# A change to a kernel

A Trainium2 kernel in raw Bass. Each change is traced through the code before it is run; then its result is given, and at the end why.

## The inputs

From the reference program:

~~~python
kernel_name = 'mk_gnn_ffn_d2_gnn_r16_4bb171'
~~~

The reference program's inputs, by name, type and shape:

~~~text
x: float32 [6250, 256]
src: int32 [100000]
dst: int32 [100000]
edge_attr_4: float32 [100000, 4]
edge_weight: float32 [100000]
L0_gnn_W1: float32 [256, 512]
L0_gnn_b1: float32 [512]
L0_gnn_W2: float32 [512, 256]
L0_gnn_b2: float32 [256]
L0_ffn_router_w: float32 [8, 256]
L0_ffn_w1: float32 [8, 256, 256]
L0_ffn_b1: float32 [8, 256]
L0_ffn_w2: float32 [8, 256, 256]
L0_ffn_b2: float32 [8, 256]
L1_gnn_mlp_w: float32 [5, 512, 256]
L1_gnn_mlp_b: float32 [5, 256]
L1_gnn_ew1: float32 [5, 1, 128]
L1_gnn_ew2: float32 [5, 3, 128]
L1_gnn_bn_g: float32 [5, 256]
L1_gnn_bn_b: float32 [5, 256]
L1_ffn_W_gat: float32 [256, 16]
L1_ffn_att_src: float32 [4, 4]
L1_ffn_att_dst: float32 [4, 4]
L1_ffn_b_gat: float32 [16]
L1_ffn_ln_gamma: float32 [16]
L1_ffn_ln_beta: float32 [16]
L1_ffn_W1: float32 [4, 256, 512]
L1_ffn_b1: float32 [4, 512]
L1_ffn_W2: float32 [4, 512, 256]
L1_ffn_b2: float32 [4, 256]
L1_ffn_edge_index: int32 [2, 65536]
~~~

## The kernel

This version passes the check below. Parts that the changes do not touch are left out, as marked.

~~~python
from contextlib import ExitStack
import concourse.bass as bass
from concourse import mybir
F32 = mybir.dt.float32
I32 = mybir.dt.int32
BF16 = mybir.dt.bfloat16
ALU = mybir.AluOpType
ACT = mybir.ActivationFunctionType
AX = mybir.AxisListType
ds = bass.ds
P = 128
N, D = 6250, 256
NT = -(-N // P)
NP = NT * P
FB = D // P
# ... lines 16 to 19 left out
GT = 7
NG = NT // GT
GW = GT * P
HW = GW // 2
U = 4
S = 4
SU = S * U
AHEAD = SU - U
V = 8
LAYERS = 5
HEADS, XD = 4, 4
# ... lines 31 to 35 left out
START = 1
# ... lines 37 to 46 left out
    def __init__(self, eng, sem, base=0):
        self.eng, self.sem, self.n = eng, sem, base
    def __call__(self, ins, wait=True):
# ... lines 50 to 53 left out
def hold(eng):
    eng.nop(nofuse=True)
# ... lines 56 to 60 left out
    def sb(self, name, shape, dt=F32):
        return self.ctx.enter_context(self.nc.sbuf_tensor(f"{self.name}_{name}", shape, dt))[:]
    def ps(self, name, shape):
        return self.ctx.enter_context(self.nc.psum_tensor(f"{self.name}_{name}", shape, F32))[:]
    def sem(self, name, dma=False, pool_dma=False):
        handle = self.nc.alloc_semaphore(f"{self.name}_{name}")
        if not pool_dma:
            self.sems.append(handle)
        if not (dma or pool_dma):
            self.nc.sync.sem_inc(handle, START)
        return handle
class Sort:
    def __init__(self, sp, sh, parts, T, nchunks, key, rec, row, cw):
        self.sh, self.parts, self.T, self.nchunks = sh, parts, T, nchunks
# ... lines 75 to 83 left out
        self.after = sp.sb("after", [NT, nchunks])
        self.sums = sp.ps("sums", [P, 512])
        self.earlier, self.all = self.sums[:, 0:NT], self.sums[:, 64:64 + NT]
# ... lines 87 to 89 left out
        self.link, self.summed, self.turned = sp.sem("link"), sp.sem("summed"), sp.sem("turned")
        self.after_done, self.winsum, self.rows_done = sp.sem("after_done"), sp.sem("winsum"), sp.sem("rows_done")
    def dve(self, nc, dve):
        sh, parts = self.sh, self.parts
        link = Chain(dve, self.link)
# ... lines 95 to 100 left out
        before = link.n
# ... lines 102 to 112 left out
        link = Chain(dve, self.link, before + NT)
# ... lines 114 to 120 left out
        before = link.n
        def placed(w, n):
            done = before + w * 3
# ... lines 124 to 141 left out
        link = Chain(dve, self.link, before + NT * 3)
# ... lines 143 to 159 left out
    def pe(self, nc, pe):
        sh, parts = self.sh, self.parts
# ... lines 162 to 174 left out
        self.parts, self.T, self.row, self.rec, self.table, self.words = parts, T, row, rec, table, words
# ... lines 176 to 213 left out
class Gather:
    def __init__(self, sp, nchunks, edges, words, table, width, tracked=True, place=True):
# ... lines 216 to 218 left out
        self.rows = [sp.sb(f"rows{s}", [P, U, width]) for s in range(S)] if place else None
        self.ready = [sp.sem(f"ready{s}") for s in range(S)]
        self.here = [sp.sem(f"here{s}", pool_dma=True) for s in range(S)]
        self.used = sp.sem("used") if tracked else None
    def act_set(self, nc, act, it, i, s):
        act.wait_ge(self.used, START + it * SU + s * U)
        nodes = self.edges[:, ds(i * SU + s * U, U), 0].bitcast(I32)
        nc.scalar.copy(self.idx[s], nodes).then_inc(self.ready[s], 1)
    def pool_set(self, nc, pool, it, s):
        pool.wait_ge(self.ready[s], START + it + 1)
        hold(pool)
        for u in range(U):
            nc.gpsimd.indirect_dma_start(
                out=self.rows[s][:, u, :], out_offset=None, in_=self.table,
                in_offset=bass.IndirectOffsetOnAxis(ap=self.idx[s][:, u:u + 1], axis=0)).then_inc(self.here[s], 16)
class Aggregate:
    def __init__(self, sp, sh, g, edges, cw, agg, weighted, agge=None, place=True):
        self.sh, self.g, self.edges, self.cw, self.agg, self.weighted, self.agge = sh, g, edges, cw, agg, weighted, agge
# ... lines 237 to 243 left out
    def dve(self, nc, dve, it0, edge_terms):
        turns = self.g.turns
        def turn(i, last):
# ... lines 247 to 256 left out
    def _matrices(self, nc, dve, it, i, s, edge_terms):
        dve.wait_ge(self.g.used, START + it * SU + s * U)
# ... lines 259 to 267 left out
        if edge_terms:
            dve.wait_ge(self.g.here[s], it * (16 * U) + 16 * U)
# ... lines 270 to 272 left out
    def _sums(self, nc, dve, it, i, s, edge_terms):
        for u, w in enumerate(windows_of(nc, mybir.EngineType.DVE, self.cw, i * SU + s * U, U)):
            dve.wait_ge(self.g.used, START + it * SU + (s * U + u + 1 + AHEAD))
            dve.wait_ge(self.added[(u - 1) % U], START + it * S + s + (u > 0))
# ... lines 277 to 279 left out
            if edge_terms:
                dve.wait_ge(self.edge_added, START + it * SU + (s * U + u + U))
                te = self.agge[:, ds(w * P, P)]
                nc.vector.tensor_tensor(te, te, self.bank[u][0:4, D:D + P], ALU.add).then_inc(self.edge_added, 1)
    def pe_set(self, nc, pe, it, s, edge_terms):
        pe.wait_ge(self.hot_ready, START + it * S + (s + 1))
        pe.wait_ge(self.g.here[s], it * (16 * U) + 16 * U)
        for u in range(U):
            pe.wait_ge(self.added[u], START + it * S + s)
            if edge_terms:
                pe.wait_ge(self.edge_added, START + it * SU + (s * U + u + 1))
# ... lines 291 to 297 left out
def group_rows(table, g):
    return table[ds(g * GW, GW), :].rearrange("(t p) d -> p t d", p=P)
class Ffn:
    def __init__(self, sp, sh, tok, E, HB, w1, b1, w2, b2, func, share, base, out):
        self.sh, self.tok, self.E, self.HB, self.func, self.share = sh, tok, E, HB, func, share
# ... lines 303 to 311 left out
        self.loaded, self.pre_done = sp.sem("loaded", dma=True), sp.sem("pre_done")
# ... lines 313 to 315 left out
        self.base_here, self.link, self.stored = sp.sem("base_here", dma=True), sp.sem("link"), sp.sem("stored")
# ... lines 317 to 326 left out
    def sp(self, nc, sp):
        def group(g):
            sp.wait_ge(self.stored, START + g * 16)
            hold(sp)
            sp.dma_start(self.acc, group_rows(self.base, g)).then_inc(self.base_here, 16)
            for j in range(4):
                sp.wait_ge(self.y_used[j], START + (g + 1) * (self.E * len(range(j, GT, 4))))
                hold(sp)
        with sp.Fori(0, NG - 1) as g:
            group(g)
            sp.dma_start(group_rows(self.out, g), self.acc).then_inc(self.stored, 16)
        group(NG - 1)
        rows = self.out.shape[0] - (NG - 1) * GW
        whole, rest = rows // P, rows % P
        at = (NG - 1) * GW
        sp.dma_start(self.out[at:at + whole * P, :].rearrange("(t p) d -> p t d", p=P),
                     self.acc[:, 0:whole, :]).then_inc(self.stored, 16)
        if rest:
            sp.dma_start(self.out[at + whole * P:at + rows, :], self.acc[0:rest, whole, :]).then_inc(self.stored, 16)
        sp.wait_ge(self.stored, START + NG * 16 + (16 if rest else 0))
    def pe(self, nc, pe):
        E, HB = self.E, self.HB
# ... lines 349 to 389 left out
    def dve(self, nc, dve):
        E = self.E
        dve.wait_ge(self.loaded, self.LOADS)
        hold(dve)
        with dve.Fori(0, NG) as g:
            dve.wait_ge(self.base_here, (g + 1) * 16)
            for e in range(E):
                for s in range(GT):
# ... lines 398 to 402 left out
                    nc.vector.scalar_tensor_tensor(a, self.b2[:, e, :], share, a, ALU.mult,
                                                   ALU.add).then_inc(self.link, 1)
                    dve.wait_ge(self.link, START + (g * E + e) * GT + s + 1)
                    dve.wait_ge(self.y_done, START + (g * E + e + self.nh) * GT + s + 1)
                    nc.vector.scalar_tensor_tensor(a, self.y[j][:, 0:D], share, a, ALU.mult,
# ... lines 408 to 417 stand in the diff
            self.turn = [sp.ps(f"turn{j}", [P, 512]) for j in range(4)]
        self.here, self.link, self.stored = sp.sem("here", dma=True), sp.sem("link"), sp.sem("stored")
        self.var_done, self.root_done = sp.sem("var_done"), sp.sem("root_done")
        self.turned, self.xn_done, self.out_done = sp.sem("turned"), sp.sem("xn_done"), sp.sem("out_done")
        self.stores = (normed is not None) + (both is not None) + (summed is not None)
        if tok is not None:
            self.slot = sp.sb("slot", [P, GT, D])
            self.copied = [sp.sem(f"copied{j}") for j in range(2)]
            self.slotted = sp.sem("slotted")
        if head is not None:
            self.M = head_out.shape[2]
            self.prod = sp.ps("prod", [P, 512])
            self.head_done, self.head_used = sp.sem("head_done"), sp.sem("head_used")
        if add is not None:
            self.raw = sp.sb("raw", [P, FB, GW])
# ... lines 433 to 472 stand in the diff
                ins = nc.vector.bn_aggr(self.mv[:, t, :], self.stats[:, t, :])
            link(ins)
# ... lines 475 to 489 stand in the diff
                dve.wait_ge(self.head_done, START + (g + 1) * GT)
# ... lines 491 to 496 stand in the diff
        with pe.Fori(0, NG) as g:
            if self.add is not None:
                pe.wait_ge(self.applied, START + g + 1)
                for t in range(GT):
                    j = t % 2
                    pe.wait_ge(self.added[j], START + g * (4 - j) + t // 2)
                    for f in range(FB):
                        ins = nc.tensor.transpose(self.turn[j][:, f * P:(f + 1) * P],
                                                  self.raw[:, f, t * P:(t + 1) * P], self.sh.ident)
# ... lines 506 to 514 left out
            for t in range(GT):
# ... lines 516 to 521 left out
                ins.then_inc(self.turned, 1)
# ... lines 523 to 526 left out
    def act(self, nc, act):
        with act.Fori(0, NG) as g:
# ... lines 529 to 536 left out
            for t in range(GT if self.tok is not None else 0):
                j = t % 2
                act.wait_ge(self.turned, START + g * GT + t + 1)
                if self.head is not None:
                    act.wait_ge(self.head_done, START + g * GT)
                    nc.scalar.copy(self.slot[:, t, :], self.turn[2 + j][:, 0:D]).then_inc(self.slotted, 1)
                nc.scalar.copy(self.tok[:, :, ds((g * GT + t) * P, P)],
                               self.turn[2 + j][:, 0:D].rearrange("p (f n) -> p f n", f=FB)).then_inc(self.copied[j], 1)
class Degree:
    COLS = 16
    def __init__(self, sp, sh, win, place, out):
        self.sh, self.win, self.place, self.out = sh, win, place, out
# ... lines 549 to 555 left out
        self.made, self.link = sp.sem("made"), sp.sem("link")
        self.counted = sp.sem("counted")
        self.some_done, self.root_done = sp.sem("some_done"), sp.sem("root_done")
        self.dinv_done, self.turned = sp.sem("dinv_done"), sp.sem("turned")
        self.stored = sp.sem("stored", dma=True)
    def dve(self, nc, dve):
        sh, n = self.sh, self.COLS
# ... lines 563 to 574 left out
        link = Chain(dve, self.link)
# ... lines 576 to 579 left out
        nc.vector.tensor_tensor(self.dinv, self.dinv, self.low, ALU.mult).then_inc(self.dinv_done, 1)
        dve.wait_ge(self.turned, START + 1)
        link(nc.vector.tensor_copy(sh.dinv_col, self.col))
    def pe(self, nc, pe):
# ... lines 584 to 597 left out
        nc.tensor.transpose(self.col, self.dinv, self.sh.ident[0:NT, 0:NT]).then_inc(self.turned, 1)
# ... lines 599 to 601 left out
    def sp(self, nc, sp):
        sp.wait_ge(self.dinv_done, START + 1)
        sp.dma_start(self.out, self.dinv).then_inc(self.stored, 16)
        sp.wait_ge(self.stored, 16)
class Layers:
    TILES = NP // HW
    LAST = N - (NP // HW - 1) * HW
    def __init__(self, sp, sh, scat, edges, cw, table, mlp_w, mlp_b, ew1, ew2, bn_g, bn_b):
        self.sh, self.scat, self.d, self.table = sh, scat, (mlp_w, mlp_b, ew1, ew2, bn_g, bn_b), table
# ... lines 611 to 613 left out
        both = FB * GW
        place = sp.sb("place", [P, S * U * TW])
        self.g.rows = [place[:, s * U * TW:(s + 1) * U * TW].rearrange("p (u w) -> p u w", u=U) for s in range(S)]
# ... lines 617 to 621 left out
        self.rows = hots[:, 0:GT * TW].rearrange("p (t w) -> p t w", t=GT)
        self.w, self.ew = sp.sb("w", [P, 2 * FB, D]), sp.sb("ew", [4, D])
        self.b, self.bn_g, self.bn_b = (sp.sb(n, [P, LAYERS * FB]) for n in ("b", "bn_g", "bn_b"))
        self.stats, self.mv = sp.sb("stats", [P, FB, self.TILES, 6]), sp.sb("mv", [P, FB, 2])
        self.rstd, self.part = sp.sb("rstd", [P, FB]), sp.sb("part", [P, FB])
        self.turn = [sp.ps(f"turn{j}", [P, 512]) for j in range(2)]
        self.edge = sp.ps("edge", [P, 2, 512])
        self.link, self.var_done, self.root_done = sp.sem("link"), sp.sem("var_done"), sp.sem("root_done")
        self.loaded, self.w_here = sp.sem("loaded", dma=True), sp.sem("w_here", dma=True)
        self.normed, self.back = sp.sem("normed"), sp.sem("back")
        self.turned = sp.sem("turned")
        self.row_done = [sp.sem(f"row_done{j}") for j in range(2)]
        self.stored, self.zeroed = [sp.sem(f"stored{n}") for n in range(2)], sp.sem("zeroed")
# ... lines 635 to 641 left out
    def groups(self, eng, group):
        with eng.Fori(0, NG // 2) as i:
            for j in range(2):
                group(i * 2 + j, j)
        group(NG - 1, 0)
    def sp(self, nc, sp):
        mlp_w, mlp_b, ew1, ew2, bn_g, bn_b = self.d
        for to, src in ((self.b, mlp_b), (self.bn_g, bn_g), (self.bn_b, bn_b)):
            sp.dma_start(to, src.rearrange("l (f p) -> p (l f)", p=P),
                         allow_slow_non_contiguous=True).then_inc(self.loaded, 16)
        def layer(l, first):
# ... lines 653 to 656 left out
            sp.dma_start(self.ew[0:3, P:D], ew2[ds(l, 1)].rearrange("l k d -> (l k) d")).then_inc(self.w_here, 16)
            with sp.Fori(0, NG) as g:
                it = l * NG + g
                for n, (t0, t1) in enumerate(self.PARTS):
# ... lines 661 to 663 left out
                    sp.dma_start(group_rows(self.table, g)[:, t0:t1, :],
                                 self.rows[:, t0:t1, :]).then_inc(self.stored[n], 16)
        self.each(sp, layer)
    PARTS = ((0, GT // 2 + 1), (GT // 2 + 1, GT))
    def act(self, nc, act):
        sh = self.sh
        act.wait_ge(self.loaded, 48)
        nc.scalar.sem_inc(self.relu_done, 1)
        def layer(l, first):
            act.wait_ge(self.bn_ready, START + l + 1)
            hold(act)
            def group(g, j):
                it = l * NG + g
                func = ACT.Identity if first else ACT.Relu
                act.wait_ge(self.turned, START + it * GT)
                hold(act)
                for f in range(FB):
                    ins = nc.scalar.activation(self.slot[j][:, f, :], sh.h[:, f, ds(g * GW, GW)], func,
                                               bias=sh.shift[:, f:f + 1], scale=sh.scale[:, f:f + 1])
                ins.then_inc(self.normed, 1)
                if not first:
                    for f in range(FB):
                        here = sh.h[:, f, ds(g * GW, GW)]
                        ins = nc.scalar.activation(here, here, func, bias=sh.shift[:, f:f + 1],
                                                   scale=sh.scale[:, f:f + 1])
                    ins.then_inc(self.back, 1)
# ... lines 690 to 704 left out
    def pool(self, nc, pool):
        def layer(l, first):
# ... lines 707 to 712 left out
            for n in range(2):
                pool.wait_ge(self.stored[n], START + (l + 1) * (NG * 16))
# ... lines 715 to 722 left out
    def pe(self, nc, pe):
        sh = self.sh
        nc.tensor.sem_inc(self.g.used, AHEAD)
        nc.tensor.sem_inc(self.a.edge_added, U)
        nc.tensor.sem_inc(self.turned, GT)
        nc.tensor.sem_inc(self.mixed, 1)
        def layer(l, first):
            def group(g, j):
                it = l * NG + g
                pe.wait_ge(self.normed, START + it + 1)
                for t in range(GT):
                    b = t % 2
                    pe.wait_ge(self.row_done[b], START + it * (4 - b) + t // 2)
                    for f in range(FB):
                        ins = nc.tensor.transpose(self.turn[b][:, f * P:(f + 1) * P],
                                                  self.slot[j][:, f, t * P:(t + 1) * P], sh.ident)
                    ins.then_inc(self.turned, 1)
# ... lines 740 to 749 left out
            else:
                pe.wait_ge(self.back, START + l * NG)
# ... lines 752 to 781 left out
    def dve(self, nc, dve):
        sh = self.sh
# ... lines 784 to 789 left out
        before = link0.n
        def layer(l, first):
            with dve.Fori(0, NG) as g:
                it = l * NG + g
                for n, (t0, t1) in enumerate(self.PARTS):
                    dve.wait_ge(self.stored[n], START + it * 16)
                    nc.vector.tensor_copy(self.rows[:, t0:t1, D:TW], sh.dinv_col[:, ds(g * GT + t0, t1 - t0)].rearrange(
                        "p (t o) -> p t o", o=1).to_broadcast([P, t1 - t0, TW - D]))
                    for t in range(t0, t1):
                        dve.wait_ge(self.turned, START + it * GT + (t + 1 + GT))
                        nc.vector.tensor_scalar(self.rows[:, t, 0:D], self.turn[t % 2][:, 0:D],
                                                sh.dinv_col[:, ds(g * GT + t, 1)], None,
                                                ALU.mult).then_inc(self.row_done[t % 2], 1)
            dve.wait_ge(self.zeroed, START + l + 2)
            for n in range(2):
                dve.wait_ge(self.stored[n], START + (l + 1) * (NG * 16))
# ... lines 806 to 842 left out
            nc.vector.tensor_scalar(self.rstd, self.mv[:, :, 1], BN_EPS, None, ALU.add).then_inc(self.var_done, 1)
# ... lines 844 to 847 left out
            nc.vector.tensor_tensor(sh.shift, self.bn_b[:, ds(l * FB, FB)], self.part,
                                    ALU.subtract).then_inc(self.bn_ready, 1)
# ... lines 850 to 858 left out
class Shares:
# ... lines 860 to 864 left out
    def dve(self, nc, dve, link):
        E = self.E
        wide = lambda x: x.rearrange("p (t o) -> p t o", o=1).to_broadcast([P, NT, E])
        link(nc.vector.tensor_reduce(self.most, self.v, AX.X, ALU.max))
        nc.vector.tensor_tensor(self.ex, self.v, wide(self.most), ALU.subtract).then_inc(self.low_done, 1)
# ... lines 870 to 883 left out
class Attention:
    def __init__(self, sp, sh, h16, table, edges, cw, share, d):
        self.sh, self.h16, self.table, self.edges, self.cw, self.d = sh, h16, table, edges, cw, d
# ... lines 887 to 889 left out
        self.all = sh.agg.rearrange("p f n -> p (f n)")[:, 0:NC2 * AW].rearrange("p (c w) -> p c w", w=AW)
# ... lines 891 to 893 left out
        self.node = sp.sb("node", [P, NT, 2 * HEADS])
        self.top, self.low = sp.sb("top", [P, NT, HEADS]), sp.sb("low", [P, NT, HEADS])
        self.sums = sp.sb("sums", [P, NT, AW])
        self.cold = [sp.sb(f"cold{s}", [P, U, P], BF16) for s in range(S)]
        self.off = sp.sb("off", [P, HEADS, P], BF16)
        self.diag = [sp.sb(f"diag{s}", [P, U, HEADS, P]) for s in range(S)]
        self.hot, self.turned = ([d.rearrange("p u a n -> p (u a n)").bitcast(BF16)[:, h * V * P:(h + 1) * V * P].rearrange(
# ... lines 901 to 906 stand in the diff
        self.node3 = sp.sb("node3", [P, NT, 3, 2 * HEADS], BF16)
        self.banks = [sp.ps(f"banks{h}", [P, U, 512]) for h in range(2)]
        self.pt, self.pn = self.banks[0][:, 0, :].bitcast(BF16), [self.banks[0][:, 2 + h, :] for h in range(2)]
        self.pd = [self.banks[1][:, h, :] for h in range(2)]
        self.loaded, self.stored = sp.sem("loaded", dma=True), sp.sem("stored", dma=True)
        names = ("link", "rows_ready", "kept", "diag_done", "cold_ready", "maxed", "hot2", "turn_done", "turn_kept",
                 "nodes_done", "z_done", "ex_done", "split", "pay_done", "paid", "summed")
        (self.link, self.rows_ready, self.kept, self.diag_done, self.cold_ready, self.maxed, self.hot2, self.turn_done,
         self.turn_kept, self.nodes_done, self.z_done, self.ex_done, self.split, self.pay_done, self.paid,
         self.summed) = (sp.sem(n) for n in names)
# ... lines 917 to 920 left out
    def sp(self, nc, sp):
        for n, src in enumerate(self.d):
            sp.dma_start(self.att[:, n, :], src.partition_broadcast(P)).then_inc(self.loaded, 16)
        sp.wait_ge(self.rows_ready, START + 1)
        hold(sp)
        sp.dma_start(self.table.rearrange("(t p) w -> p t w", p=P), self.row).then_inc(self.stored, 16)
    def pool(self, nc, pool):
        pool.wait_ge(self.stored, 16)
        hold(pool)
        with pool.Fori(0, self.turns) as i:
            for s in range(S):
                self.g.pool_set(nc, pool, i, s)
    def act(self, nc, act):
        sh = self.sh
        nodes = lambda c: self.edges[:, ds(c, U), 0].bitcast(I32)
        for s in range(S):
            nc.scalar.copy(self.g.idx[s], nodes(s * U)).then_inc(self.g.ready[s], 1)
        with act.Fori(0, self.turns) as i:
# ... lines 939 to 958 stand in the diff
        keep_turned(0, 0)
        self.steps(act, step)
        act.wait_ge(self.var_done, START + 1)
        nc.scalar.activation(self.top[:, :, 0], self.top[:, :, 0], ACT.Sqrt).then_inc(self.root_done, 1)
        self.gate.act(nc, act)
    def steps(self, eng, step):
        with eng.Fori(0, self.pairs - 1) as i:
# ... lines 966 to 968 left out
            step(self.pairs * 2 - 2 + h, h, h == 1)
    def pe(self, nc, pe):
        sh = self.sh
        nc.tensor.sem_inc(self.spread, S)
        with pe.Fori(0, self.turns) as i:
# ... lines 974 to 979 stand in the diff
                    nc.tensor.matmul(bank, sh.ones, self.diag[s][:, u].rearrange("p a n -> p (a n)"), start=True,
                                     stop=False)
                    ins = nc.tensor.matmul(bank, self.cold[s][:, u, :], self.off.rearrange("p a n -> p (a n)"),
                                           start=False, stop=True)
                ins.then_inc(self.spread, 1)
        def look_up(k, h):
            pe.wait_ge(self.hot2, START + k + 1)
            pe.wait_ge(self.turn_kept, START + k)
            for u in range(V):
                ins = nc.tensor.transpose(self.pt[:, u * P:(u + 1) * P], self.hot[h][:, u, :], self.ident)
            ins.then_inc(self.turn_done, 1)
            windows = windows_of(nc, mybir.EngineType.PE, self.cw, k * V, V)
# ... lines 992 to 1001 stand in the diff
            for u in range(V):
                for q in range(3):
                    ins = nc.tensor.matmul(self.pd[h][:, u * 32:u * 32 + AW], self.hot[h][:, u, :],
                                           self.pay3[h][:, q, u, :], start=(q == 0), stop=(q == 2))
            ins.then_inc(self.paid, 1)
        def step(k, h, last):
            if not last:
                look_up(k + 1, 1 - h)
            pay(k, h)
        pe.wait_ge(self.reduced, START + self.turns * S + 2)
        look_up(0, 0)
        self.steps(pe, step)
    def dve(self, nc, dve):
        sh = self.sh
        link = Chain(dve, self.link)
# ... lines 1017 to 1019 left out
        for n, to in ((0, self.row[:, :, 0:HEADS]), (1, self.node[:, :, 0:HEADS])):
            link(nc.vector.tensor_tensor(self.prod, self.h16, across(n), ALU.mult))
            link(nc.vector.tensor_reduce(to, by_head(self.prod), AX.X, ALU.add))
        nc.vector.tensor_copy(self.row[:, :, HEADS:AW], self.h16).then_inc(self.rows_ready, 1)
        for a in range(HEADS):
            link(nc.vector.tensor_scalar(self.off[:, a, :], sh.ident, -BIG, None, ALU.mult))
        link(nc.vector.memset(self.top, -3e38))
        link(nc.vector.memset(self.sums, 0.0))
        nc.vector.sem_inc(self.reduced, 2)
        def matrices(k, c, s):
            dve.wait_ge(self.spread, START + k + 1)
            hold(dve)
            for u in range(U):
# ... lines 1033 to 1038 stand in the diff
                if not (last and s == S - 1):
                    matrices(k + 1, c + U, (s + 1) % S)
                red = self.red[s % 2]
# ... lines 1042 to 1047 stand in the diff
                    dve.wait_ge(self.maxed, START + c + u)
# ... lines 1049 to 1054 stand in the diff
        dve.wait_ge(self.maxed, START + NC2)
        link(nc.vector.tensor_tensor(self.top, self.top, self.node[:, :, 0:HEADS], ALU.add))
        link(nc.vector.tensor_scalar(self.low, self.top, 0.2, None, ALU.mult))
        link(nc.vector.tensor_tensor(self.node[:, :, HEADS:2 * HEADS], self.top, self.low, ALU.max))
        node_rest = self.prod[:, :, 0:2 * HEADS]
        link(nc.vector.tensor_copy(self.ident, sh.ident))
        link(nc.vector.tensor_copy(self.node3[:, :, 0, :], self.node))
        link(nc.vector.tensor_tensor(node_rest, self.node, self.node3[:, :, 0, :], ALU.subtract))
        link(nc.vector.tensor_copy(self.node3[:, :, 1, :], node_rest))
        link(nc.vector.tensor_tensor(self.node3[:, :, 2, :], node_rest, self.node3[:, :, 1, :], ALU.subtract))
        dve.wait_ge(self.kept, START + NC2 // U)
# ... lines 1066 to 1074 left out
        def cut(k, h, part):
# ... lines 1076 to 1079 left out
            elif part == 1:
                nc.vector.tensor_tensor(rest, pay, pay3[:, 0], ALU.subtract).then_inc(self.split, 1)
            elif part == 2:
                nc.vector.tensor_copy(pay3[:, 1], rest).then_inc(self.split, 1)
            else:
                nc.vector.tensor_tensor(pay3[:, 2], rest, pay3[:, 1], ALU.subtract).then_inc(self.pay_done, 1)
        def add(k, h, last=False):
            windows = windows_of(nc, mybir.EngineType.DVE, self.cw, k * V, V)
            dve.wait_ge(self.paid, START + k + 1)
            hold(dve)
            for u, w in enumerate(windows):
                dve.wait_ge(self.summed, START + k * V + u)
                to = self.sums[:, ds(w, 1), :].rearrange("p o c -> p (o c)")
                nc.vector.tensor_tensor(to, to, self.pd[h][:, u * 32:u * 32 + AW], ALU.add).then_inc(self.summed, 1)
                if u < 4 and not last:
# ... lines 1095 to 1109 stand in the diff
            pay = self.pay[h][:, :, HEADS:AW].rearrange("p u (a x) -> p u a x", a=HEADS)
            ex = self.pay[h][:, :, 0:HEADS].rearrange("p u (a o) -> p u a o", o=1).to_broadcast([P, V, HEADS, XD])
            nc.vector.tensor_tensor(pay, rows[:, :, HEADS:AW].rearrange("p u (a x) -> p u a x", a=HEADS), ex,
                                    ALU.mult).then_inc(self.split, 1)
            if first:
# ... lines 1115 to 1127 left out
        dve.wait_ge(self.summed, START + NC2)
# ... lines 1129 to 1131 left out
        wide = self.low.rearrange("p t (a o) -> p t a o", o=1).to_broadcast([P, NT, HEADS, XD])
# ... lines 1133 to 1141 left out
        nc.vector.tensor_scalar(mean, mean, 1.0 / HX, LN_EPS, ALU.mult, ALU.add).then_inc(self.var_done, 1)
# ... lines 1143 to 1150 left out
class AddTurned:
    def __init__(self, sp, sh, table):
        self.sh, self.table = sh, table
        self.x = [sp.sb(f"x{j}", [P, D]) for j in range(2)]
        self.turn = [sp.ps(f"turn{j}", [P, 512]) for j in range(2)]
        self.here = [sp.sem(f"here{j}", dma=True) for j in range(2)]
        self.turned = [sp.sem(f"turned{j}") for j in range(2)]
# ... lines 1158 to 1163 left out
    def sp(self, nc, sp):
        def load(t, j, n):
            sp.wait_ge(self.turned[j], START + n)
            hold(sp)
            sp.dma_start(self.x[j], self.table[ds(t * P, P), :]).then_inc(self.here[j], 16)
        self.tiles(sp, load)
    def pe(self, nc, pe):
        def turn(t, j, n):
            pe.wait_ge(self.here[j], n * 16 + 16)
# ... lines 1173 to 1176 left out
            ins.then_inc(self.turned[j], 1)
        self.tiles(pe, turn)
    def dve(self, nc, dve):
        def add(t, j, n):
            dve.wait_ge(self.turned[j], START + n + 1)
# ... lines 1182 to 1185 left out
def program(nc, x, src, dst, edge_attr_4, edge_weight, L0_gnn_W1, L0_gnn_b1, L0_gnn_W2, L0_gnn_b2, L0_ffn_router_w,
# ... lines 1187 to 1189 left out
    table = lambda name, shape: nc.dram_tensor(name, shape, F32, kind="Internal").ap()
    x0, xn0, x1, both1, x2, x3 = (table(n, [NP, D]) for n in ("x0", "xn0", "x1", "both1", "x2", "x3"))
# ... lines 1192 to 1196 left out
    with ExitStack() as whole:
        sb = lambda name, shape, dt=F32: whole.enter_context(nc.sbuf_tensor(name, shape, dt))[:]
        sh = Shared()
        rows = sb("rows", [P, NP])
        cwC, cwD = rows[32:33, 0:NC1].bitcast(I32), rows[64:65, 0:NC2].bitcast(I32)
        sh.agge = rows[0:4, :]
        sh.h, sh.agg = sb("h", [P, FB, NP]), sb("agg", [P, FB, NP])
        sh.ident, sh.iota, sh.ones, sh.below = (sb(n, [P, P]) for n in ("ident", "iota", "ones", "below"))
        sh.wincol = sb("wincol", [P, NT])
        sh.scale, sh.shift, sh.dinv_col = sb("scale", [P, FB]), sb("shift", [P, FB]), sb("dinv_col", [P, NT])
# ... lines 1207 to 1225 left out
        sh.chunkrow = take(P, NC1)
# ... lines 1227 to 1240 left out
        def setup(space):
# ... lines 1242 to 1245 left out
            loaded, stored = sp_.sem("loaded", dma=True), sp_.sem("stored", dma=True)
            const, padded, recs, ready = (sp_.sem(n) for n in ("const", "padded", "recs", "ready"))
            cut1 = lambda a: a.rearrange("(p t) -> p t", p=E1P)
            with nc.Block() as block:
                @block.sync
                def _(sp):
                    sp.dma_start(src_sb, cut1(src)).then_inc(loaded, 16)
# ... lines 1253 to 1258 left out
                    sp.dma_start(x0[0:N, :], x).then_inc(stored, 16)
                    sp.wait_ge(padded, START + 4)
                    hold(sp)
                    sp.dma_start(x0[N:NP, :], zero).then_inc(stored, 16)
                    for pad, lst in zip(pads, (listA, listC, listD)):
                        sp.dma_start(lanes(lst), pad.rearrange("p c w -> p (c w)")).then_inc(stored, 16)
                    sp.wait_ge(stored, 5 * 16)
                    sp.wait_ge(recs, START + 1)
                @block.gpsimd
                def _(pool):
# ... lines 1269 to 1276 left out
                    nc.gpsimd.memset(sh.ident, 0.0).then_inc(const, 1)
# ... lines 1278 to 1291 left out
                def _(act):
# ... lines 1293 to 1296 left out
                    nc.scalar.copy(recC.bitcast(I32)[:, :, 0], src_sb)
                    nc.scalar.copy(recC[:, :, 2:6], attr_sb)
                    nc.scalar.copy(recD.bitcast(I32)[:, :, 0], from_sb).then_inc(recs, 1)
                @block.vector
                def _(dve):
                    dve.wait_ge(loaded, 6 * 16)
                    dve.wait_ge(ready, START + 1)
                    sort.dve(nc, dve)
                @block.tensor
                def _(pe):
# ... lines 1307 to 1313 stand in the diff
                deg = Degree(space("deg"), sh, sortC.win, recC[:, :, 1], dinv)
                sortD = Sort(space("sortD"), sh, P, E2T, NC2, to_sb, recD, rowD, cwD)
                with nc.Block() as block:
                    @block.sync
                    def _(sp):
                        norm.sp(nc, sp)
                        deg.sp(nc, sp)
                    @block.scalar
                    def _(act):
                        norm.act(nc, act)
# ... lines 1324 to 1339 left out
        def first_sums(space):
# ... lines 1341 to 1344 left out
            here, zeroed = sp_.sem("here", dma=True), sp_.sem("zeroed")
            with nc.Block() as block:
                @block.sync
                def _(sp):
                    sp.dma_start(edges.rearrange("p c w -> p (c w)"), lanes(listA)).then_inc(here, 16)
                @block.scalar
                def _(act):
                    act.wait_ge(here, 16)
# ... lines 1353 to 1362 left out
                def _(dve):
                    nc.vector.memset(sh.agg, 0.0).then_inc(zeroed, 1)
                    dve.wait_ge(zeroed, START + 1)
                    dve.wait_ge(here, 16)
# ... lines 1367 to 1389 left out
        def dense(space, ffn, pool_part=None, ones=None):
            with nc.Block() as block:
# ... lines 1392 to 1402 left out
                def _(dve):
                    if ones is not None:
                        tile, done = ones
                        nc.vector.memset(tile, 1.0).then_inc(done, 1)
                        dve.wait_ge(done, START + 1)
# ... lines 1408 to 1412 left out
        def first_ffn(space):
# ... lines 1414 to 1419 left out
            dense(space, ffn, lambda pool: scatC.pool(nc, pool, sum(PARTS_C[:1]), PARTS_C[1], False),
                  (share, sp_.sem("done")))
        def first_mixture(space):
            sp_ = space("mix")
            share = sp_.sb("share", [P, NT, XB])
            with ExitStack() as part:
# ... lines 1426 to 1428 left out
                norm = Norm(space2("norm"), sh, x1, both=both1, tok=sh.agg, head=head, head_out=logits)
                gate = Shares(space2("gate"), logits, XB, True, share)
                head_here, link, done = q.sem("head_here", dma=True), q.sem("link"), q.sem("done")
                with nc.Block() as block:
# ... lines 1433 to 1450 left out
                    def _(dve):
                        norm.dve(nc, dve)
                        dve.wait_ge(norm.head_used, START + NG)
# ... lines 1454 to 1460 left out
        def messages(space):
# ... lines 1462 to 1464 left out
            here = sp_.sem("here", dma=True)
            with ExitStack() as part:
                space2 = lambda n: Space(nc, part, sp_.sems, "msg_" + n)
                norm = Norm(space2("norm"), sh, x2, tok=sh.h)
                with nc.Block() as block:
                    @block.sync
                    def _(sp):
                        sp.dma_start(edges.rearrange("p c w -> p (c w)"), lanes(listC)).then_inc(here, 16)
                        sp.dma_start(sh.dinv_row, dinv.rearrange("t p -> (t p)").partition_broadcast(P)).then_inc(here, 16)
                        norm.sp(nc, sp)
                        sp.wait_ge(here, 32)
# ... lines 1476 to 1502 left out
        def last_mixture(space):
            sp_ = space("gat")
            share = sp_.sb("share", [P, NT, XD])
            with ExitStack() as part:
# ... lines 1507 to 1509 left out
                here = q.sem("here", dma=True)
                with ExitStack() as part1:
                    space3 = lambda n: Space(nc, part1, sp_.sems, "gat_" + n)
                    head = space3("head").sb("w", [P, FB, HX])
                    norm = Norm(space3("norm"), sh, x2, tok=sh.h, head=head, head_out=h16, add=sh.h, summed=x3)
                    with nc.Block() as block:
                        @block.sync
                        def _(sp):
                            sp.dma_start(head, L1_ffn_W_gat.rearrange("(f p) m -> p f m", p=P)).then_inc(here, 16)
                            sp.dma_start(edges[:, 0:NC2, :].rearrange("p c w -> p (c w)"),
                                         lanes(listD)).then_inc(here, 16)
                            norm.sp(nc, sp)
                            sp.wait_ge(here, 32)
# ... lines 1523 to 1581 left out
~~~

## The check

Each version is built for the chip and then run in the instruction-level simulator with its race detector on. The run must end, and the outputs must be finite and agree with the reference within bounds. A version can fail by a data race, a semaphore race, a deadlock, NaN or inf, wrong values, a read of memory that it has not written, or a refusal by the build. The simulator fills memory that was never written with NaN and refuses most reads of bytes that still belong to an earlier tile. The race detector takes semaphore waits and drains, with what follows from them, as order. Queue order serves between TensorE's matmuls and transposes, except in the row-tile case below; on another engine it does not order a compute instruction's write after an earlier compute instruction's read, whatever the distance. It also counts as data races, when nothing orders them, two engines on one PSUM bank and 32-partition quadrant, reads included; two matmuls from different row tiles of one tiling mode into one bank and quadrant; and two Pool instructions in which different Q7 cores both read or both write the same 16 partitions, the cores being counted from each operand's start partition. A wait on an engine's compute instruction covers its earlier compute instructions. Most reads of SBUF or PSUM bytes last written under another tensor's name are refused, padding included.

## Change 1, to the kernel above

~~~diff
--- before.py
+++ after.py
@@ -408,10 +408,11 @@
                                                    ALU.add).then_inc(self.y_used[j], 1)
 class Norm:
     def __init__(self, sp, sh, src, normed=None, both=None, tok=None, head=None, head_out=None, add=None,
-                 summed=None):
+                 summed=None, depth=2):
         self.sh, self.src, self.normed, self.both, self.tok = sh, src, normed, both, tok
         self.head, self.head_out, self.add, self.summed = head, head_out, add, summed
-        self.x, self.xn = sp.sb("x", [P, GT, D]), sp.sb("xn", [P, GT, D])
+        self.depth = depth
+        self.x, self.xn = [sp.sb(f"x{j}", [P, GT, D]) for j in range(depth)], sp.sb("xn", [P, GT, D])
         self.sum = sp.sb("sum", [P, GT, D]) if both is not None else None
         self.stats, self.mv, self.rstd = sp.sb("stats", [P, GT, 6]), sp.sb("mv", [P, GT, 2]), sp.sb("rstd", [P, GT])
         if tok is not None:
@@ -433,40 +434,58 @@
             self.applied = sp.sem("applied")
             self.added = [sp.sem(f"added{j}") for j in range(2)]
             self.add_turned = sp.sem("add_turned")
+    def groups(self, eng, group):
+        with eng.Fori(0, NG // 2) as i:
+            for j in range(2):
+                group(i * 2 + j, j, False)
+        group(NG - 1, 0, True)
     def sp(self, nc, sp):
-        with sp.Fori(0, NG) as g:
-            sp.wait_ge(self.stored, START + g * (16 * self.stores))
+        def load(g, j):
+            sp.dma_start(self.x[j % self.depth], group_rows(self.src, g)).then_inc(self.here, 16)
+        def load_next(g, j):
+            done = g + (2 - self.depth)
+            sp.wait_ge(self.stored, START + done * (16 * self.stores))
             hold(sp)
-            sp.wait_ge(self.out_done, START + g)
+            sp.wait_ge(self.out_done, START + done)
             hold(sp)
-            sp.dma_start(self.x, group_rows(self.src, g)).then_inc(self.here, 16)
+            load(g + 1, j + 1)
+        def store(g, j):
             if self.summed is not None:
                 sp.wait_ge(self.added[0], START + (g + 1) * 4)
                 hold(sp)
                 sp.wait_ge(self.added[1], START + (g + 1) * 3)
                 hold(sp)
-                sp.dma_start(group_rows(self.summed, g), self.x).then_inc(self.stored, 16)
+                sp.dma_start(group_rows(self.summed, g), self.x[j % self.depth]).then_inc(self.stored, 16)
             sp.wait_ge(self.out_done, START + g + 1)
             hold(sp)
             if self.normed is not None:
                 sp.dma_start(group_rows(self.normed, g), self.xn).then_inc(self.stored, 16)
             if self.both is not None:
                 sp.dma_start(group_rows(self.both, g), self.sum).then_inc(self.stored, 16)
+        def group(g, j, last):
+            if self.depth == 2 and not last:
+                load_next(g, j)
+            store(g, j)
+            if self.depth == 1 and not last:
+                load_next(g, j)
+        load(0, 0)
+        self.groups(sp, group)
         sp.wait_ge(self.stored, START + NG * 16 * self.stores)
     PER = 3
     def dve(self, nc, dve):
-        with dve.Fori(0, NG) as g:
+        def group(g, j, last):
+            x = self.x[j % self.depth]
             link = Chain(dve, self.link, g * self.PER)
             dve.wait_ge(self.here, (g + 1) * 16)
             if self.add is not None:
                 for t in range(GT):
                     dve.wait_ge(self.add_turned, START + g * GT + t + 1)
-                    nc.vector.tensor_tensor(self.x[:, t, :], self.x[:, t, :], self.turn[t % 2][:, 0:D],
+                    nc.vector.tensor_tensor(x[:, t, :], x[:, t, :], self.turn[t % 2][:, 0:D],
                                             ALU.add).then_inc(self.added[t % 2], 1)
                 dve.wait_ge(self.added[0], START + (g + 1) * 4)
                 dve.wait_ge(self.added[1], START + (g + 1) * 3)
             for t in range(GT):
-                ins = nc.vector.bn_stats(self.stats[:, t, :], self.x[:, t, :])
+                ins = nc.vector.bn_stats(self.stats[:, t, :], x[:, t, :])
             link(ins)
             hold(dve)
             for t in range(GT):
@@ -475,15 +494,17 @@
             nc.vector.tensor_scalar(self.rstd, self.mv[:, :, 1], LN_EPS, None, ALU.add).then_inc(self.var_done, 1)
             dve.wait_ge(self.root_done, START + g + 1)
             link(nc.vector.reciprocal(self.rstd, self.rstd))
+            if self.normed is not None or self.both is not None:
+                dve.wait_ge(self.stored, START + g * (16 * self.stores))
             if self.tok is not None:
                 dve.wait_ge(self.turned, START + g * GT)
             for t in range(GT):
-                ins = nc.vector.tensor_scalar(self.xn[:, t, :], self.x[:, t, :], self.mv[:, t, 0:1],
+                ins = nc.vector.tensor_scalar(self.xn[:, t, :], x[:, t, :], self.mv[:, t, 0:1],
                                               self.rstd[:, t:t + 1], ALU.subtract, ALU.mult)
                 ins.then_inc(self.xn_done, 1)
             dve.wait_ge(self.xn_done, START + (g + 1) * GT)
             if self.both is not None:
-                nc.vector.tensor_tensor(self.sum, self.x, self.xn, ALU.add).then_inc(self.out_done, 1)
+                nc.vector.tensor_tensor(self.sum, x, self.xn, ALU.add).then_inc(self.out_done, 1)
             else:
                 nc.vector.sem_inc(self.out_done, 1)
             if self.head is not None:
@@ -491,6 +512,7 @@
                 nc.vector.tensor_copy(self.head_out[:, ds(g * GT, GT), :],
                                       self.prod[:, 0:GT * 64].rearrange("p (t m) -> p t m", t=GT)[:, :, 0:self.M]
                                       ).then_inc(self.head_used, 1)
+        self.groups(dve, group)
     def pe(self, nc, pe):
         if self.add is None and self.tok is None:
             return
@@ -901,6 +923,7 @@
             "p (u n) -> p u n", u=V) for h in range(2)] for d in self.diag[0:2])
         self.ident = sp.sb("ident", [P, P], BF16)
         self.red = [sp.sb(f"red{h}", [P, U, HEADS]) for h in range(2)]
+        self.target = sp.sb("target", [P, V, 2 * HEADS])
         self.z, self.z2 = sp.sb("z", [P, V, HEADS]), sp.sb("z2", [P, V, HEADS])
         self.pay, self.pay_rest = [sp.sb(f"pay{h}", [P, V, AW]) for h in range(2)], sp.sb("pay_rest", [P, V, AW])
         self.pay3 = [sp.sb(f"pay3_{h}", [P, 3, V, AW], BF16) for h in range(2)]
@@ -939,20 +962,19 @@
             for s in range(S):
                 act.wait_ge(self.g.here[s], i * (16 * U) + 16 * U)
                 c = i * SU + s * U
-                hold(act)
-                nc.scalar.copy(self.all[:, ds(c, U), :], self.g.rows[s]).then_inc(self.kept, 1)
                 act.wait_ge(self.spread, START + i * S + (s + 1))
-                for u in range(U):
+                for u in range(U - 1):
                     for a in range(HEADS):
                         ins = nc.scalar.activation(self.diag[s][:, u, a, :], sh.ident, ACT.Copy,
                                                    scale=self.g.rows[s][:, u, a:a + 1])
                 ins.then_inc(self.diag_done, 1)
+                act.wait_ge(self.kept, START + i * S + (s + 1))
                 nc.scalar.copy(self.g.idx[s], nodes(c + SU)).then_inc(self.g.ready[s], 1)
         def keep_turned(k, h):
             act.wait_ge(self.turn_done, START + k + 1)
             nc.scalar.copy(self.turned[h].rearrange("p u n -> p (u n)"), self.pt).then_inc(self.turn_kept, 1)
         def step(k, h, last):
-            act.wait_ge(self.z_done, START + k * 3 + 3)
+            act.wait_ge(self.z_done, START + k * 4 + 4)
             nc.scalar.activation(self.pay[h][:, :, 0:HEADS], self.z, ACT.Exp).then_inc(self.ex_done, 1)
             if not last:
                 keep_turned(k + 1, 1 - h)
@@ -974,6 +996,7 @@
             for s in range(S):
                 pe.wait_ge(self.diag_done, START + i * S + (s + 1))
                 pe.wait_ge(self.cold_ready, START + i * S + (s + 1))
+                pe.wait_ge(self.kept, START + i * S + (s + 1))
                 pe.wait_ge(self.reduced, START + i * S + (s + 1))
                 for u in range(U):
                     bank = self.banks[s % 2][:, u, :]
@@ -992,10 +1015,9 @@
             pe.wait_ge(self.turn_kept, START + k + 1)
             hold(pe)
             for u, w in enumerate(windows):
-                for q in range(3):
-                    ins = nc.tensor.matmul(self.pn[h][:, u * 2 * HEADS:(u + 1) * 2 * HEADS], self.turned[h][:, u, :],
-                                           self.node3[:, ds(w, 1), q, :].rearrange("p o c -> p (o c)"),
-                                           start=(q == 0), stop=(q == 2))
+                ins = nc.tensor.matmul(self.pn[h][:, u * 6 * HEADS:(u + 1) * 6 * HEADS], self.turned[h][:, u, :],
+                                       self.node3[:, ds(w, 1), :, :].rearrange("p o q c -> p (o q c)"),
+                                       start=True, stop=True)
             ins.then_inc(self.nodes_done, 1)
         def pay(k, h):
             pe.wait_ge(self.pay_done, START + k + 1)
@@ -1033,6 +1055,15 @@
                 ins = nc.vector.tensor_scalar(self.cold[s][:, u, :], sh.iota, self.edges[:, ds(c + u, 1), 1], None,
                                               ALU.not_equal)
             ins.then_inc(self.cold_ready, 1)
+        def keep(i, s):
+            dve.wait_ge(self.g.here[s], i * (16 * U) + 16 * U)
+            hold(dve)
+            rows = self.g.rows[s]
+            nc.vector.tensor_copy(self.all[:, ds(i * SU + s * U, U), :], rows)
+            wide = [P, HEADS, P]
+            nc.vector.tensor_tensor(self.diag[s][:, U - 1], sh.ident.rearrange("p (o n) -> p o n", o=1).to_broadcast(wide),
+                                    rows[:, U - 1, 0:HEADS].rearrange("p (a o) -> p a o", o=1).to_broadcast(wide),
+                                    ALU.mult).then_inc(self.kept, 1)
         def largest(i, last):
             for s in range(S):
                 k, c = i * S + s, i * SU + s * U
@@ -1042,6 +1073,10 @@
                 dve.wait_ge(self.spread, START + k + (1 + S))
                 nc.vector.tensor_reduce(red, self.banks[s % 2].rearrange("p u (a n) -> p u a n", a=HEADS), AX.X,
                                         ALU.max).then_inc(self.reduced, 1)
+                if s + 1 < S:
+                    keep(i, s + 1)
+                elif not last:
+                    keep(i + 1, 0)
                 windows = windows_of(nc, mybir.EngineType.DVE, self.cw, c, U)
                 dve.wait_ge(self.reduced, START + k + 3)
                 for u, w in enumerate(windows):
@@ -1049,6 +1084,7 @@
                     to = self.top[:, ds(w, 1), :]
                     nc.vector.tensor_tensor(to, to, red[:, u:u + 1, :], ALU.max).then_inc(self.maxed, 1)
         matrices(0, 0, 0)
+        keep(0, 0)
         with dve.Fori(0, self.turns - 1) as i:
             largest(i, False)
         largest(self.turns - 1, True)
@@ -1095,15 +1131,19 @@
                     cut(k + 1, 1 - h, u)
         def step(k, h, last, first=False):
             rows = self.all[:, ds(k * V, V), :]
-            pn = self.pn[h][:, 0:V * 2 * HEADS].rearrange("p (u c) -> p u c", u=V)
+            parts = self.pn[h][:, 0:V * 6 * HEADS].rearrange("p (u q c) -> p u c q", u=V, q=3)
             dve.wait_ge(self.nodes_done, START + k + 1)
             dve.wait_ge(self.ex_done, START + k)
             hold(dve)
-            nc.vector.tensor_tensor(self.z, rows[:, :, 0:HEADS], pn[:, :, 0:HEADS], ALU.add).then_inc(self.z_done, 1)
-            dve.wait_ge(self.z_done, START + k * 3 + 1)
+            nc.vector.tensor_reduce(self.target, parts, AX.X, ALU.add).then_inc(self.z_done, 1)
+            dve.wait_ge(self.z_done, START + k * 4 + 1)
+            nc.vector.tensor_tensor(self.z, rows[:, :, 0:HEADS], self.target[:, :, 0:HEADS],
+                                    ALU.add).then_inc(self.z_done, 1)
+            dve.wait_ge(self.z_done, START + k * 4 + 2)
             nc.vector.scalar_tensor_tensor(self.z2, self.z, 0.2, self.z, ALU.mult, ALU.max).then_inc(self.z_done, 1)
-            dve.wait_ge(self.z_done, START + k * 3 + 2)
-            nc.vector.tensor_tensor(self.z, self.z2, pn[:, :, HEADS:2 * HEADS], ALU.subtract).then_inc(self.z_done, 1)
+            dve.wait_ge(self.z_done, START + k * 4 + 3)
+            nc.vector.tensor_tensor(self.z, self.z2, self.target[:, :, HEADS:2 * HEADS],
+                                    ALU.subtract).then_inc(self.z_done, 1)
             if not last:
                 edge_matrices(k + 1, 1 - h)
             dve.wait_ge(self.ex_done, START + k + 1)
@@ -1307,7 +1347,7 @@
                     pe.wait_ge(ready, START + 1)
                     sort.pe(nc, pe)
         def place_first(space):
-            norm = Norm(space("norm"), sh, x0, normed=xn0)
+            norm = Norm(space("norm"), sh, x0, normed=xn0, depth=1)
             scat = Scatter(space("scat"), E1P, E1T, NC1, rowA, recA, listA, RA)
             with ExitStack() as psum:
                 sortC = Sort(space("sortC"), sh, E1P, E1T, NC1, dst_sb, recC, rowC, cwC)
~~~

### Trace

Step 1. Inventory, in diff order.
- Norm constructor: `depth=2`; `self.x` becomes `depth` tensors of [P, 7, 256] F32 (7168 bytes per partition each).
- Norm `groups`, `sp`, `dve`: loads run one group ahead at depth 2. Semaphores touched are `here`, `stored`, `out_done`, `added`; a wait on `stored` is added before the `xn` write.
- Attention constructor: `target` [P, 8, 8] F32, 256 bytes per partition.
- Attention `act`: the copy into `self.all` leaves, diag slices u = 0..2 remain, and `kept` is waited before `idx` is rewritten. `z_done` counts 4 per step.
- Attention `pe`: a wait on `kept`; one node matmul per u, 24 columns wide in `pn[h]`.
- Attention `dve`: `keep` writes `self.all` and `diag[s][:, 3]`; `step` reduces three parts into `target`.
- `place_first`: `depth=1`.

Step 2. Group numbering in Norm. NT = 49, GT = 7, NG = 7. `Fori(0, NG // 2)` gives i = 0..2, groups 0..5 with j alternating 0, 1; then `group(NG - 1, 0, True)` is group 6 in slot 0. `load(g + 1, j + 1)` from g = 1, j = 1 uses 2 % 2 = slot 0 for group 2, which the vector side also reads from slot 0. From g = 5, group 6 goes to slot 0. Slots agree on both engines.

Step 3. Is a slot overwritten too early at depth 2? `done = g + (2 - self.depth)` = g. Group 2 is loaded from `load_next(1, 1)` after `out_done >= START + 1` and `stored >= START + 1 * 16 * stores`. The vector engine increments `out_done` for group 0 after `xn_done` reached START + 7, and with `both` on the last read of x itself. The summed store of x0 is counted by `stored`. At g = 5 the waits stand at START + 5, covering group 4, the previous owner of slot 0. The bytes are free each time.

Step 4. What identifies a landed load? There is one semaphore: `self.here, self.link, self.stored = sp.sem("here", dma=True), ...`, which no hunk alters. Both slots do `.then_inc(self.here, 16)`. The vector engine waits `dve.wait_ge(self.here, (g + 1) * 16)`.

First trip at depth 2: `load(0, 0)` is issued. Then `group(0, 0, False)` calls `load_next(0, 0)`: `stored >= START + 0` and `out_done >= START + 0` hold at once, since both start at START. `load(1, 1)` is issued with nothing having waited for load 0. Two DMAs into x0 and x1 are in flight, each adding up to 16 to `here`. The wait for group 0 is `here >= 16`.

Can load 1 contribute to it? The Trainium skill's DMA page says a DMA's 16 increments come from engines that finish independently, that completion is not FIFO per issuing engine, and that with two in-flight DMAs sharing one semaphore a wait meant for the first can pass on early completions of the second. Eight increments from each load satisfy 16 while x0 is half landed. Issue order on the sync queue does not put all of load 0's increments ahead of load 1's. The next vector work is either `bn_stats(self.stats[:, t, :], x[:, t, :])` or the add into x, with only this wait protecting it.

Middle trip, in the Norm without stores (`x2, tok=sh.h`): `load_next(2, 0)` waits `out_done >= START + 2`, so groups 0 and 1 are consumed, but load 2 may still be in flight when load 3 is issued. The wait for group 2, `here >= 48`, is open to load 3's increments. Last trip of that Norm: load 6 follows `out_done >= START + 5`; load 5 may be unfinished, so the wait at 96 is ambiguous too. Nothing between the two loads closes this in the cases named (loads 0 and 1, and the later pairs in the Norm without stores): `hold(sp)` only follows waits on `stored` and `out_done`.

Step 5. Does the depth-1 user escape? In `place_first`, `store` precedes `load_next`, with done = g + 1. Load 1 waits `out_done >= START + 1`, which the vector engine reaches only after its own `here >= 16`. One load is in flight at a time, so that Norm is sound. The printed Norms with `both=both1`, with `x2, tok=sh.h`, and with `summed=x3` take the default depth 2 and have the defect of step 4.

Step 6. `stored` in Norm. With `both`, store g follows `out_done >= START + g + 1`, and the vector engine has by then passed `stored >= START + g * 16`, so a single store is in flight. With `summed`, store g follows `added` for group g; `load_next(g)` waited stores below g for every g < 6. For g = 6, x slot 0's load 6 waited only stores below 5. Store 5 may still be in flight when store 6 is issued, but the only later wait is the total, START + 7 * 16. The moved protection of `xn` and `sum` is the new wait on `stored` ahead of the `xn` write.

Step 7. Attention `keep`. `keep(0, 0)` waits `here[0] >= 64`, then writes `self.all` chunks 0..3 and `diag[0][:, 3]`, reaching `kept` START + 1. Scalar waits START + 1 before rewriting `idx[0]`, so the vector read of `rows[0]` precedes the next gather. For chunk k + 1, `keep` runs after `spread >= START + k + 1 + S`; `spread` begins S ahead, so chunk k's matmuls, and k - 3 in the same slot, are done. Scalar writes u = 0..2, vector u = 3: disjoint bytes. PE waits both `diag_done` and `kept`.

Does it cycle? PE chunk k needs `kept` START + k + 1, issued during chunk k - 1 after its reduce, so no cycle arises. At a turn's end `keep(i + 1, 0)` needs a gather triggered after `kept` of (i, 0), long done. The operands are SBUF tensors starting at partition 0, legal for the vector engine. Totals reach START + NC2 // U, the printed wait before phase two.

Step 8. Node lookup. 8 × 24 = 192 fp32 columns fit one bank; each matmul is a complete group, so clearing bits harms no open sum. "(u q c) -> u c q" matches the written order, and the reduce over q gives the former sum in `target`. One PSUM input is legal. `z_done` runs 4k + 1 to 4k + 4 and scalar waits 4k + 4. `target` is rewritten at k + 1 only after `ex_done >= START + k + 1`, which follows 4k + 4. `pn[h]` is rewritten for k + 2 after PE's `pay(k)` waited `pay_done`, later than that reduce.

Step 9. Space grows by 7168 bytes in each depth-2 Norm and 256 in Attention. Several allocations are left out, so the total cannot be formed.

Step 10. Weighing. Attention closes by its own waits. The certain fault is in Norm at depth 2: from the first trip, `here >= (g + 1) * 16` can be met by increments of two unordered DMAs. That ambiguity exists on every schedule, so the detector is expected to report a semaphore race on `here`; stale reads of x would be its data-side consequence. A space refusal stays possible but is unsupported by the printed lines.

Verdict before the run: it fails with a semaphore race (chance of passing: 7 in 100).

### Result

The version failed with a semaphore race.

~~~text
SemaphoreRace: DVE (I-3405) waits for semaphore $190 mix_norm_here >= 16, which can be met by SP (I-3017) (incremented it to 16) and also by SP (I-3041) (incremented it to 32): on hardware the wait may pass after either.
~~~

## Trying a fix

Step 4 found this fault. $190 mix_norm_here is Norm's one `here`: DVE's wait for >= 16 is group 0's, and SP's I-3017 and I-3041 are load(0, 0) and load(1, 1). Each slot needs its own semaphore and its own count.

~~~diff
--- before.py
+++ after.py
@@ -418,5 +418,6 @@
         if tok is not None:
             self.turn = [sp.ps(f"turn{j}", [P, 512]) for j in range(4)]
-        self.here, self.link, self.stored = sp.sem("here", dma=True), sp.sem("link"), sp.sem("stored")
+        self.here = [sp.sem(f"here{j}", dma=True) for j in range(depth)]
+        self.link, self.stored = sp.sem("link"), sp.sem("stored")
         self.var_done, self.root_done = sp.sem("var_done"), sp.sem("root_done")
         self.turned, self.xn_done, self.out_done = sp.sem("turned"), sp.sem("xn_done"), sp.sem("out_done")
@@ -438,9 +439,9 @@
         with eng.Fori(0, NG // 2) as i:
             for j in range(2):
-                group(i * 2 + j, j, False)
-        group(NG - 1, 0, True)
+                group(i * 2 + j, j, i, False)
+        group(NG - 1, 0, NG // 2, True)
     def sp(self, nc, sp):
         def load(g, j):
-            sp.dma_start(self.x[j % self.depth], group_rows(self.src, g)).then_inc(self.here, 16)
+            sp.dma_start(self.x[j % self.depth], group_rows(self.src, g)).then_inc(self.here[j % self.depth], 16)
         def load_next(g, j):
             done = g + (2 - self.depth)
@@ -463,5 +464,5 @@
             if self.both is not None:
                 sp.dma_start(group_rows(self.both, g), self.sum).then_inc(self.stored, 16)
-        def group(g, j, last):
+        def group(g, j, n, last):
             if self.depth == 2 and not last:
                 load_next(g, j)
@@ -474,8 +475,8 @@
     PER = 3
     def dve(self, nc, dve):
-        def group(g, j, last):
+        def group(g, j, n, last):
             x = self.x[j % self.depth]
             link = Chain(dve, self.link, g * self.PER)
-            dve.wait_ge(self.here, (g + 1) * 16)
+            dve.wait_ge(self.here[j % self.depth], ((n if self.depth == 2 else g) + 1) * 16)
             if self.add is not None:
                 for t in range(GT):
~~~

Slot 0 takes loads 0, 2, 4, 6 and slot 1 takes 1, 3, 5, so the waits reach 64 and 48. The next load of a slot follows `out_done` of its previous group, hence that group's wait, and cannot meet it. Depth 1 keeps its count g + 1. Each depth-2 Norm takes one more semaphore, whose total is not printed, and a left-out use of `here` or a fault hidden in Attention remains possible. A pass is likely. Chance of passing: 84 in 100.

The patched version passed the check.

The run confirms that with one semaphore and one count per slot the check finds no race, and that the deeper `Norm` and the Attention hunks pass together; no run tested those hunks alone, and the patched version was not run on a chip. The patch cures the fault: it adds no wait and keeps the load one group ahead. It gives up one more semaphore per depth-2 `Norm`. The printed lines show no other place to mend.

## Why change 1 failed

The rule that decides is in the message and on the Trainium skill's DMA page, which reports stale data on trn2 from two in-flight DMAs sharing a semaphore.

Before the change each load waited `out_done >= START + g`, which the vector engine raised only after its wait for the previous load, so one load was in flight.

A chip could compute statistics on half-landed rows; not run.

The trace in hindsight. The verdict was right, and step 4 decided it: 8 + 8 increments can meet 16, and its waits at 48 and 96 recount correctly.

Step 3 is false where it says "the waits stand at START + 5": that holds for `out_done`, while the `stored` wait is START + 5 * 16 * `stores`, START + 80 with one store. Its conclusion is unaffected. Step 4 is also too narrow where it says `hold(sp)` "only follows waits on `stored` and `out_done`": with `summed` set, `store` also holds after waits on `added`, but those cover group g and not load g + 1, so that conclusion stands too.

Step 9 left the space total open because allocations are left out; the patched version keeps the two x tensors and `target`, so the space doubt is settled. That pass also supports steps 7 and 8 under the checker. No second fault showed.

To carry over. When a load that was issued only after its predecessor's consumer finished is moved one group ahead into a second slot, check that the slot is free, and also that the new load's increments cannot help to meet the wait for the earlier load. A completion semaphore and a count for each slot ensure this and keep the overlap. One shared semaphore is also sound where the later load is ordered after that wait, or after the increments that the wait counts.
